# Masked cross-attention followed by a quantised feed-forward block, 32 batches

A Trainium2 kernel in raw Bass, and a series of changes to it. Each change is traced through the code, then its result is given.

The kernel runs 32 batches as pairs, with a prologue, a dynamic loop and, except on Pool, an epilogue on each engine, and places its PSUM work by the slot lists in `PASS`. SP loads context and masks into double-buffered slots `p` and stores results; Pool builds constants, the masked queries, `keys_r` and `masked`. PE does transposes, projections, the products for the row maxima, scores and value products; ACT evacuates part of the banks, sums the masks and computes the exponentials; DVE takes the remaining banks, flags, maxima and quantisation. All order between engines comes from explicit semaphores, most of whose wait values are computed from the batch number. Three shared PSUM banks rotate under `bank_full` and `left_bank`.

## The inputs

The reference program's inputs, by name, type and shape:

~~~text
x: float32 [32, 56, 128]
ctx_1024: float32 [32, 1500, 128]
mask_Bx1xSxS2_ik1: int32 [32, 1, 56, 1500]
L0_xattn_Wq: float32 [128, 128]
L0_xattn_bq: float32 [128]
L0_xattn_Wk: float32 [128, 128]
L0_xattn_bk: float32 [128]
L0_xattn_Wv: float32 [128, 128]
L0_xattn_bv: float32 [128]
L0_xattn_Wo: float32 [128, 128]
L0_xattn_bo: float32 [128]
L0_ffn_w1: float32 [512, 128]
L0_ffn_w2: float32 [128, 512]
~~~

## The kernel

This version passes the check below. Parts that the changes do not touch are left out, as marked.

~~~python
from contextlib import ExitStack
import concourse.bass as bass
from concourse import mybir
F32 = mybir.dt.float32
F32R = mybir.dt.float32r
BF16 = mybir.dt.bfloat16
I32 = mybir.dt.int32
ALU = mybir.AluOpType
ACT = mybir.ActivationFunctionType
AX = mybir.AxisListType
B, SQ, D = 32, 56, 128
SK = 1500
H = 16
HD = D // H
FF = 4 * D
KC = 125
NC = SK // KC
SEG = 4 * KC
NSEG = SK // SEG
RT = 4
HT = H // RT
TR = HT * HD
QH = SQ // 2
UC = HT * QH
TC = 2 * UC
ONE = QH
PAIR = 2 * SQ
NW = NC // 2
NV = H // 2
VT = 4 * HD
VH = 2 * HD
NT = B * SQ // PAIR
BIG = float(2 ** 30)
TURN = (0, 1, 2, 0)
MAGIC = 1.5 * 2 ** 23
EPS = 1e-5
RSQRT_BITS = float(0x5F3759DF)
AHEAD = {"T": 2, "K": 2, "F": 2, "V": 1, "M": 1, "R": 1, "D": -1, "sum": 2, "some": 2, "neg": 1, "own": -1}
NGRP = 4
NBANK = 3
OF_PAIR = "OHGUY"
BANKED = "TKFVMRDOHGUYXQZWB"
TAKEN_BY_DVE = "FMRQZWDBOHUY"
COUNT = {"T": 3, "K": 3, "F": 1, "V": 3, "M": 24, "R": 1, "D": 1}
def order(text):
    tokens = []
    for word in text.split():
        kind = word.rstrip("0123456789")
        n = int(word[len(kind):] or 0)
        tokens += [("M", 3 * n + u) for u in range(3)] if kind == "M" else [(kind, n)]
    return tokens
STEADY = order("""
    own s0 T0 T1 D f0 M0 T2 S1 M1 P0 V0 S2 M2 K0 sum S3 M3 M4 some P1 V1 S4 M5 F K1 S5 M6 M7 neg K2 P2 R V2
""")
def with_more(more, ahead=(-1, 0, 1, 2), base=STEADY):
    at = {order(word)[0]: order(text) for word, text in more.items()}
    out = []
    for slot in base:
        if AHEAD.get(slot[0], 0) in ahead:
            out.append(slot)
        out += at.get(slot, [])
    return out
PROJECT = {"S1": "O", "P0": "rows0", "P1": "rows1"}
FEED_FORWARD = {"f0": "H", "S1": "G", "P0": "hid0", "V0": "hid1", "S3": "hid2", "some": "hid3", "P1": "U", "S4": "Y"}
LEAD = "T0 T1 T2 sum " + " ".join(f"M{n}" for n in range(8)) + " neg R some F K0 K1 K2 V0 V1 V2"
PASS = {
# ... lines 67 to 77 left out
PREVIOUS = {"lead": "open", "first_even": "lead", "first_odd": "first_even", "even": "odd", "odd": "even",
            "last_even": "odd", "last_odd": "last_even", "tail": "last_odd"}
NG = 4
NP = 6
FLAT = {how: [s for s in PASS[how] if s[0] in BANKED] for how in PASS}
def banks(slots):
    bank = {s: (n - len(slots)) % NBANK for n, s in enumerate(slots)}
    return bank
BANK = {how: banks(FLAT[how]) for how in PASS}
def uses(how, bank):
    return sum(b == bank for b in BANK[how].values())
def fills_before(how, i, bank):
    first = sum(uses(h, bank) for h in ("open", "lead", "first_even", "first_odd"))
    body = uses("even", bank) + uses("odd", bank)
    if how in ("even", "odd"):
        return first + (i - 1) * body + (uses("even", bank) if how == "odd" else 0)
    order = ["open", "lead", "first_even", "first_odd", None, "last_even", "last_odd", "tail"]
    return sum((B // 2 - 2) * body if h is None else uses(h, bank) for h in order[:order.index(how)])
def before(how, slot):
    bank, at = BANK[how][slot], FLAT[how].index(slot)
    here = [s for s in FLAT[how][:at] if BANK[how][s] == bank]
    if here:
        return here[-1], 0
    if how == "open":
        return None, 0
    there = PREVIOUS[how]
    return [s for s in FLAT[there] if BANK[there][s] == bank][-1], 1
def xattn_ffn(nc, x, ctx_in, mask, wq, bq, wk, bk, wv, bv, wo, bo, w1, w2, out):
    es = ExitStack()
    with es:
        def sb(name, shape, dt=F32):
            return es.enter_context(nc.sbuf_tensor(name, shape, dt))
        def sem(name):
            return es.enter_context(nc.semaphore(name))
        ident = sb("ident", [128, 128])
        ident_bf = sb("ident_bf", [128, 128], BF16)
        ones_bf = sb("ones_bf", [128, 128], BF16)
        ones_f = sb("ones_f", [128, 128])
        head_of_row = sb("head_of_row", [128, 2, HT, QH])
        own_query = sb("own_query", [128, QH])
        mask_of = sb("mask_of", [128, 2, HT, QH], F32R)
        wq_sb = sb("wq_sb", [D, D])
        bq_sb = sb("bq_sb", [D, 1])
# ... lines 121 to 128 left out
        every_eight = sb("every_eight", [128, 2 * HD])
        own_half = sb("own_half", [128, 2])
        bo_sb = sb("bo_sb", [PAIR, D])
        w1_sb = sb("w1_sb", [128, 4, D])
        w2_sb = sb("w2_sb", [D, FF])
        w1t = sb("w1t", [D, FF], BF16)
        w2t = sb("w2t", [128, 4, D], BF16)
        wsum = sb("wsum", [128, 2])
        wscale = sb("wscale", [128, 2])
        wrecip = sb("wrecip", [128, 2])
        wtern = sb("wtern", [128, 2, FF])
        wtern_bf = sb("wtern_bf", [128, 2, FF], BF16)
        x_rows = sb("x_rows", [PAIR, NT, D])
        xn = sb("xn", [PAIR, 2, 4, D])
        xn_stat = sb("xn_stat", [PAIR, 12, 4])
        xnt = sb("xnt", [D, 2, 4 * PAIR])
        q_all = sb("q_all", [D, B * SQ])
        ctx_sb = sb("ctx_sb", [KC, 2, NC, D])
        mask_sb = sb("mask_sb", [128, 2, 2, SK], I32)
        ctx_t = sb("ctx_t", [D, 2, SK])
        keys = sb("keys", [D, 2, SK])
        keys_r = sb("keys_r", [D, 2, SK], F32R)
        masked = sb("masked", [128, 2, 2, SK], F32R)
        vals = sb("vals", [KC, NC, NV, 2, VH])
        qry = sb("qry", [D, 2, TC])
        qry_r = sb("qry_r", [D, 2, TC], F32R)
        shift = sb("shift", [128, 2, 2, UC], F32R)
        mask_sum_junk = sb("mask_sum_junk", [128, 2, SEG], BF16)
        mask_sum = sb("mask_sum", [128, 2])
        some_diag = sb("some_diag", [128, 2, QH], BF16)
        q_flag = sb("q_flag", [D, SQ])
        seg_max = sb("seg_max", [UC, 2, RT, NSEG])
        neg_max = sb("neg_max", [UC, 2, RT, 32])
        probs = sb("probs", [KC, NP, RT, TC])
        pv_own = sb("pv_own", [128, 2, SQ])
        recip = sb("recip", [128, 2, SQ])
        attn = sb("attn", [128, 2, 2, SQ])
        row_n = sb("row_n", [PAIR, 1, D])
        row_scaled = sb("row_scaled", [PAIR, D])
        row_q = sb("row_q", [PAIR, D], BF16)
        row_stat = sb("row_stat", [PAIR, 16])
        row_t = sb("row_t", [D, PAIR], BF16)
        gelu = wtern[0:PAIR, 0, :]
        hid_scaled = wtern[0:PAIR, 1, :]
        hid_q = sb("hid_q", [PAIR, FF], BF16)
        hid_stat = sb("hid_stat", [PAIR, 5])
        hid_t = sb("hid_t", [D, FF // D, PAIR], BF16)
        ps_s = es.enter_context(nc.psum_tensor("ps_s", [128, RT, 512], F32))
        ps_v = es.enter_context(nc.psum_tensor("ps_v", [128, 512], F32))
        ps_p = es.enter_context(nc.psum_tensor("ps_p", [128, NBANK, 512], F32))
        x_loaded = [sem("x_loaded0"), sem("x_loaded_rest")]
        wq_loaded = sem("wq_loaded")
        wk_loaded = sem("wk_loaded")
        wv_loaded = sem("wv_loaded")
        wo_loaded = sem("wo_loaded")
# ... lines 184 to 192 left out
        keys_ready = sem("keys_ready")
        keys_rounded = sem("keys_rounded")
        vals_ready = sem("vals_ready")
        mask_biased = sem("mask_biased")
        mask_summed = sem("mask_summed")
        some_diag_ready = sem("some_diag_ready")
        q_flag_ready = sem("q_flag_ready")
# ... lines 200 to 234 left out
        def batch(i, off=0):
            return 2 * i + off, i + off // 2, off % 2
        def later(bt, n):
            b, k, p = bt
            return b + n, k + (p + n) // 2, (p + n) % 2
        def wait(e, semaphore, value):
            if not isinstance(value, int) or value > 0:
                e.wait_ge(semaphore, value)
        ctx_flat = ctx_in.rearrange("b k d -> (b k d)")
# ... lines 244 to 251 left out
        def pair_of(st):
            return st[1] - 1
        def number(slot, st):
            kind, n = slot
            if kind in AHEAD:
                return (st[0] + AHEAD[kind]) * COUNT[kind] + n + 1
            return pair_of(st) + 1 if kind in OF_PAIR else n + 1
        def wait_bank_free(e, slot, how, st):
            last, ago = before(how, slot)
            if last is not None:
                e.wait_ge(left_bank[last[0]], number(last, later(st, -ago)))
        def wait_bank_full(e, slot, how, st):
            k = BANK[how][slot]
            turn = FLAT[how][:FLAT[how].index(slot) + 1]
            e.wait_ge(bank_full[k], fills_before(how, st[1], k) + sum(BANK[how][s] == k for s in turn))
        def steps(e, step):
            step(batch(0, 0), "first_even")
            step(batch(0, 1), "first_odd")
            with e.Fori(1, B // 2 - 1) as i:
                step(batch(i, 0), "even")
                step(batch(i, 1), "odd")
            step(batch(B // 2 - 1, 0), "last_even")
            step(batch(B // 2 - 1, 1), "last_odd")
        block = es.enter_context(nc.Block())
        @block.sync
        def _(sp):
            def load_mask(e, p, at_mask):
                rows = mask_flat[bass.ds(at_mask, SQ * SK)].rearrange("(m i k) -> i m k", m=2, k=SK)
                for t in range(RT):
                    part, cut = mask_sb[TR * t:TR * t + QH, p], SEG * TURN[t]
                    e.dma_start(part[:, :, 0:SK - cut], rows[:, :, cut:SK]).then_inc(mask_loaded[p], 16)
                    if cut:
                        e.dma_start(part[:, :, SK - cut:SK], rows[:, :, 0:cut]).then_inc(mask_loaded[p], 16)
            def load(bt):
                b, k, p = bt
                at_ctx, at_mask = b * (SK * D), b * (SQ * SK)
                turned, taken = NSEG * (b - 1), NSEG * (b - 1)
                if not isinstance(b, int):
                    at_ctx, at_mask = sp.snap(at_ctx), sp.snap(at_mask)
                    turned, taken = sp.snap(turned), sp.snap(taken)
                wait(sp, ctx_t_ready, turned)
                src = ctx_flat[bass.ds(at_ctx, SK * D)].rearrange("(c k d) -> k c d", k=KC, d=D)
                sp.dma_start(ctx_sb[:, p], src).then_inc(ctx_loaded[p], 16)
                if isinstance(b, int) and b < 2:
                    sp.wait_ge(mask_cleared, b + 1)
                wait(sp, mask_biased, taken)
                if isinstance(b, int) and b == 2:
                    sp.wait_ge(mask_summed, 2)
                load_mask(sp, p, at_mask)
            def store(bt):
                t, rows = pair_of(bt), PAIR * D
                at, added = t * rows, t + 1
                if not isinstance(t, int):
                    at, added = sp.snap(at), sp.snap(added)
                sp.wait_ge(out_ready, added)
                src = x_flat[:, bass.ds(t * D if isinstance(t, int) else sp.snap(t * D), D)]
                sp.dma_start(out_flat[bass.ds(at, rows)].rearrange("(r d) -> r d", d=D), src).then_inc(stored, 16)
            def step(bt):
                b, k, p = bt
                loop = not isinstance(b, int)
                if loop or b + 3 < B:
                    load(later(bt, 3))
                if p == 1 and (loop or b > 1):
                    store(bt)
            x_groups = x_v.rearrange("t p d -> p t d")
            sp.dma_start(x_rows[:, 0:4], x_groups[:, 0:4]).then_inc(x_loaded[0], 16)
            sp.dma_start(wq_sb[:], wq).then_inc(wq_loaded, 16)
            sp.dma_start(bq_sb[:], bq.rearrange("(p a) -> p a", a=1)).then_inc(wq_loaded, 16)
            sp.wait_ge(mask_cleared, 1)
            load_mask(sp, 0, 0)
            sp.wait_ge(ctx_loaded[0], 16)
            load(batch(0, 1))
            sp.dma_start(x_rows[:, 4:NT], x_groups[:, 4:NT]).then_inc(x_loaded[1], 16)
            sp.dma_start(wv_sb[:], wv).then_inc(wv_loaded, 16)
            sp.dma_start(w1_sb[:], w1.rearrange("(a p) i -> p a i", p=128)).then_inc(ff_loaded, 16)
            sp.dma_start(w2_sb[:], w2).then_inc(ff_loaded, 16)
            sp.dma_start(wo_sb[:], wo).then_inc(wo_loaded, 16)
            sp.dma_start(bv_sb[:], bv.rearrange("(p a) -> p a", a=1)).then_inc(wo_loaded, 16)
            sp.dma_start(bo_sb[:], bo.rearrange("(a d) -> a d", a=1).to_broadcast([PAIR, D])).then_inc(wo_loaded, 16)
            load(batch(0, 2))
            sp.wait_ge(halves_known, 1)
            for t in range(2):
                for g in range(4):
                    at = VH * (4 * t + g)
                    sp.dma_start(wo_rows[VT * g:VT * g + VH, t, :], wo[at:at + VH, :]).then_inc(wo_rows_loaded, 16)
            step(batch(0, 0))
            step(batch(0, 1))
            with sp.Fori(1, B // 2 - 2) as i:
                step(batch(i, 0))
                step(batch(i, 1))
            for off in range(4):
                step(batch(B // 2 - 2, off))
            store(batch(B // 2, 1))
            sp.wait_ge(stored, 16 * NT)
        N_WQ = 2
        N_WO = 3
        N_WO_ROWS = 8
        N_MASK = RT + sum(c > 0 for c in TURN)
        @block.gpsimd
        def _(pool):
            made = 0
            def put(ins):
                nonlocal made
                made += 1
                ins.then_inc(zeroed, 1)
                pool.wait_ge(zeroed, made)
            put(pool.memset(ident[:], 0.0))
            put(pool.affine_select(out=ident[:], in_=ident[:], compare_op=ALU.not_equal, fill=1.0,
                                   base=0, pattern=[[-1, 128]], channel_multiplier=1))
            put(pool.tensor_copy(ident_bf[:], ident[:]))
            for t in range(RT):
                rows = slice(TR * t, TR * (t + 1))
                put(pool.tensor_copy(own_query[rows], ident[rows, TR * t:TR * t + QH]))
            src = own_query[:].rearrange("p (m a i) -> p m a i", m=1, a=1).to_broadcast([128, 2, HT, QH])
            put(pool.tensor_scalar(mask_of[:], src, -BIG, None, ALU.mult))
            put(pool.memset(ones_f[:], 1.0))
            pool.tensor_copy(ones_bf[:], ones_f[:]).then_inc(consts, 1)
            pool.wait_ge(consts, 1)
            put(pool.memset(head_of_row[:], 1.0))
            for t in range(RT):
                part = head_of_row[TR * t:TR * (t + 1)]
                for base, mult in ((0, 1), (HD - 1, -1)):
                    put(pool.affine_select(out=part, in_=part, compare_op=ALU.is_ge, fill=0.0, base=base,
                                           pattern=[[0, 2], [-HD * mult, HT], [0, QH]], channel_multiplier=mult))
            put(pool.memset(every_eight[:], 1.0))
            for base, mult in ((0, 1), (HD - 1, -1)):
                put(pool.affine_select(out=every_eight[:], in_=every_eight[:], compare_op=ALU.is_ge, fill=0.0,
                                       base=base, pattern=[[-HD * mult, 2 * HD]], channel_multiplier=mult))
            for a in range(2):
                put(pool.tensor_copy(den_of_row[:].rearrange("p (g a r) -> p g a r", g=4, a=2)[:, :, a, :],
                                     ident[:].rearrange("p (g a r) -> p g a r", g=4, a=2)[:, :, 1, :]))
            pool.memset(wo_rows[:], 0.0).then_inc(halves_known, 1)
            def query(bt):
                b, k, p = bt
                pool.wait_ge(q_flag_ready, b + 1)
                for low in range(2):
                    wait(pool, scores_ready[low], 2 * NW * (b - 1))
                src = q_flag[:].rearrange("p (m a i) -> p m a i", m=2, a=1).to_broadcast([D, 2, HT, QH])
                pool.tensor_tensor(qry[:, p].rearrange("p (m a i) -> p m a i", m=2, a=HT), head_of_row[:], src,
                                   ALU.mult).then_inc(qry_ready, 1)
                pool.tensor_tensor(qry_r[:, p].rearrange("p (m a i) -> p m a i", m=2, a=HT), head_of_row[:], src,
                                   ALU.mult).then_inc(qry_ready, 1)
            def round_keys(bt, n):
                b, k, p = bt
                at = slice(n * SEG, (n + 1) * SEG)
                pool.wait_ge(keys_ready, NSEG * b + n + 1)
                pool.tensor_tensor(keys_r[:, p, at], keys[:, p, at], ones_f[:, 0:1].to_broadcast([D, SEG]),
                                   ALU.mult).then_inc(keys_rounded, 1)
            def find_masked(bt):
                b, k, p = bt
                for n in range(NSEG):
                    at = slice(n * SEG, (n + 1) * SEG)
                    if isinstance(b, int) and n == 0:
                        pool.wait_ge(mask_loaded[p], 16 * N_MASK * (k + 1))
                    pool.tensor_scalar(masked[:, p, :, at], mask_sb[:, p, :, at], 0.0, None, ALU.is_equal)\
                        .then_inc(mask_biased, 1)
            def step(bt):
                round_keys(bt, 0)
                round_keys(bt, 1)
                query(bt)
                find_masked(bt)
                round_keys(bt, 2)
            find_masked(batch(0, 0))
            query(batch(0, 0))
            for n in range(NSEG):
                round_keys(batch(0, 0), n)
            step(batch(0, 1))
            step(batch(0, 2))
            pool.wait_ge(xn_ready, NGRP)
            pool.wait_ge(bo_folded, 1)
            bo_b = bo_sb[:].rearrange("p (a d) -> p a d", a=1).to_broadcast([PAIR, NT, D])
            pool.tensor_tensor(x_rows[:], x_rows[:], bo_b, ALU.add).then_inc(bo_added, 1)
            pool.wait_ge(bo_added, 1)
            step(batch(0, 3))
            with pool.Fori(2, B // 2) as i:
                step(batch(i, 0))
                step(batch(i, 1))
        @block.scalar
        def _(act):
            act.dma_start(ctx_sb[:, 0], ctx_flat[0:SK * D].rearrange("(c k d) -> k c d", k=KC, d=D))\
                .then_inc(ctx_loaded[0], 16)
            act.dma_start(wk_sb[:], wk).then_inc(wk_loaded, 16)
            act.dma_start(bk_sb[:], bk.rearrange("(p a) -> p a", a=1)).then_inc(wk_loaded, 16)
            def sum_mask(bt):
                b, k, p = bt
                act.wait_ge(mask_loaded[p], 16 * N_MASK * (k + 1))
                wait(act, some_diag_ready, b)
                for m in range(2):
                    act.activation(mask_sum_junk[:, m], mask_sb[:, p, m, 0:SEG], ACT.Abs,
                                   accum_out=mask_sum[:, m:m + 1]).then_inc(mask_summed, 1)
            def take(slot, how, st):
                kind, n = slot
                b, k, p = later(st, AHEAD.get(kind, 0))
                if kind not in "TKVXG":
                    return
                bank = ps_p[:, BANK[how][slot], :]
                wait_bank_full(act, slot, how, st)
                if kind == "T":
                    act.activation(ctx_t[:, p, n * SEG:(n + 1) * SEG], bank[:, 0:SEG], ACT.Copy)\
                        .then_inc(ctx_t_ready, 1)
                elif kind == "X":
                    if n >= 2:
                        act.wait_ge(q_copied, n - 1)
                    act.activation(xnt[:, n % 2, :], bank[:, 0:4 * PAIR], ACT.Copy).then_inc(xn_copied, 1)
                elif kind == "G":
                    act.activation(gelu, bank[0:PAIR, :], ACT.Gelu, scale=row_stat[:, 13:14]).then_inc(gelu_done, 1)
                elif kind == "K":
                    for low in range(2):
                        wait(act, scores_ready[low], 2 * (NW * (b - 2) + 2 * (n + 1)))
                    act.activation(keys[:, p, n * SEG:(n + 1) * SEG], bank[:, 0:SEG], ACT.Identity,
                                   bias=bk_sb[:, 0:1]).then_inc(keys_ready, 1)
                else:
                    wait(act, pv_done, NSEG * (b - 1) + n + 1)
                    act.activation(vals[:, 4 * n:4 * n + 4, :, 0, :].rearrange("p c v r -> p (c v) r"),
                                   bank[0:KC, :].rearrange("p (v r) -> p v r", r=VH), ACT.Copy)\
                        .then_inc(vals_ready, 1)
            def exps(bt, n):
                b, k, p = bt
                wait(act, pv_done, NSEG * b + (2 * n + 1 - NP) // NG + 1)
                at = 2 * n % NP
                for low in range(2):
                    act.wait_ge(scores_ready[low], 2 * (NW * b + n + 1))
                    src = ps_s[0:KC, 2 * low:2 * low + 2, 0:2 * TC].rearrange("p t (j x) -> p t j x", j=2)
                    dst = probs[:, at:at + 2, 2 * low:2 * low + 2, :].rearrange("p j t x -> p t j x")
                    act.activation(dst, src, ACT.Exp).then_inc(exp_done, 1)
            def sum_weights():
                act.wait_ge(ff_loaded, 32)
                act.activation(wtern[:, 0, :], w1_sb[:].rearrange("p a i -> p (a i)"), ACT.Abs,
                               accum_out=wsum[:, 0:1]).then_inc(wsum_ready, 1)
                act.activation(wtern[:, 1, :], w2_sb[:], ACT.Abs, accum_out=wsum[:, 1:2]).then_inc(wsum_ready, 1)
            def step(bt, how):
                for slot in PASS[how]:
                    kind, n = slot
                    if kind in ("S", "f"):
                        exps(bt, n)
                    elif kind == "sum":
                        sum_mask(later(bt, 2))
                    elif kind == "abs":
                        sum_weights()
                    elif kind in BANKED:
                        take(slot, how, bt)
            act.wait_ge(wk_loaded, 32)
            step(batch(-1, 0), "open")
            step(batch(-1, 1), "lead")
            steps(act, step)
            step(batch(B // 2, 0), "tail")
        @block.tensor
        def _(pe):
            pe.wait_ge(consts, 1)
            def fill(slot, how, st):
# ... lines 502 to 512 left out
                if kind == "W":
                    pe.wait_ge(wtern_ready, n + 1)
                if kind == "V" and n == 0 and how == "lead":
                    pe.wait_ge(wv_loaded, 16)
                if kind == "K" and n == 0 and how == "open":
                    pe.wait_ge(wk_loaded, 32)
                if kind == "D":
# ... lines 520 to 532 left out
                if kind == "Y":
                    pe.wait_ge(hid_t_ready, t + 1)
                if kind == "T" and n == 0:
                    pe.wait_ge(ctx_loaded[p], 16 * (k + 1))
                if kind == "K":
# ... lines 538 to 543 left out
                if kind == "T":
                    for c in range(4):
                        mm = pe.transpose(bank[:, c * KC:(c + 1) * KC], ctx_sb[:, p, 4 * n + c, :],
                                          ident[0:KC, 0:KC])
                elif kind == "K":
                    mm = pe.matmul(bank[:, 0:SEG], wk_sb[:], ctx_t[:, p, n * SEG:(n + 1) * SEG], start=True, stop=True)
                elif kind == "V":
                    for c in range(4):
                        at = (4 * n + c) * KC
                        mm = pe.matmul(bank[0:KC, c * D:(c + 1) * D], ctx_t[:, p, at:at + KC], wv_sb[:],
                                       start=True, stop=True)
                elif kind == "F":
                    mm = pe.matmul(bank[:, 0:SQ], ones_bf[:], some_diag[:].rearrange("p m i -> p (m i)"),
                                   start=True, stop=True)
                elif kind == "R":
                    for m in range(2):
                        mm = pe.transpose(bank[:, m * UC:(m + 1) * UC], neg_max[:, m].rearrange("p t r -> p (t r)"),
                                          ident[0:UC, 0:UC])
                elif kind == "X":
                    for r in range(4):
                        mm = pe.transpose(bank[:, r * PAIR:(r + 1) * PAIR], xn[:, n % 2, r, :], ident[0:PAIR, 0:PAIR])
                elif kind == "Q":
                    mm = pe.matmul(bank[:, 0:4 * PAIR], wq_sb[:], xnt[:, n % 2, :], start=True, stop=True)
                elif kind == "Z":
                    mm = pe.matmul(bank[:, 0:2], ones_f[:], wsum[:], start=True, stop=True)
                elif kind == "W":
                    for a in range(4):
# ... lines 571 to 579 left out
                elif kind == "B":
                    mm = pe.matmul(bank[0:PAIR, 0:D], ones_f[:, 0:PAIR], wo_bv[:], start=True, stop=True)
                elif kind == "H":
                    mm = pe.transpose(bank.bitcast(BF16)[:, 0:PAIR], row_q[:], ident_bf[0:PAIR, 0:PAIR])
# ... lines 584 to 594 left out
            def maxima(how, st, units):
# ... lines 596 to 598 left out
                for s in range(NSEG):
                    if 2 * RT * s in units:
                        pe.wait_ge(keys_rounded, NSEG * b + s + 1)
                        pe.wait_ge(mask_biased, NSEG * (b + 1))
                for n in units:
                    wait_bank_free(pe, ("M", n), how, st)
                for first in (True, False):
                    for n in units:
                        (s, m), t = divmod(n // RT, 2), n % RT
                        bank = ps_p[0:UC, BANK[how]["M", n], 0:SEG]
                        rows = slice(TR * t, TR * (t + 1)) if first else slice(TR * t, TR * t + QH)
                        if first:
                            pe.matmul(bank, qry_r[rows, p, UC * m:UC * (m + 1)],
                                      keys_r[rows, p, s * SEG:(s + 1) * SEG], start=True, stop=False)
                        else:
                            at = (s - TURN[t]) % NSEG * SEG
                            pe.matmul(bank, mask_of[rows, m].rearrange("p a i -> p (a i)"),
                                      masked[rows, p, m, at:at + SEG], start=False, stop=True)\
                                .then_inc(bank_full[BANK[how]["M", n]], 1)
            def open_scores(bt, n):
                b, k, p = bt
                wait(pe, exp_done, 2 * (NW * b + n))
                for j in range(2):
                    for t in range(RT):
                        rows, at = slice(TR * t, TR * (t + 1)), (2 * n + j) * KC
                        pe.matmul(ps_s[0:KC, t, TC * j:TC * (j + 1)], keys[rows, p, at:at + KC], qry[rows, p, :],
                                  start=(j == 0), stop=False, skip_group_check=True)
            def close_scores(bt, n):
# ... lines 627 to 652 left out
            def step(bt, how):
                for slot in PASS[how]:
                    kind, n = slot
                    if kind == "S":
                        open_scores(bt, n)
                        close_scores(bt, n)
                    elif kind == "s":
                        open_scores(bt, n)
                    elif kind == "f":
                        close_scores(bt, n)
                    elif kind == "M":
                        if n % 3 == 0:
                            maxima(how, bt, range(n, n + 3))
                    elif kind == "P":
                        values(bt, n)
                    elif kind in BANKED:
                        fill(slot, how, bt)
# ... lines 670 to 674 left out
        def _(dve):
            def chain(semaphore, passed):
                count = 0
                def link(*linked):
                    nonlocal count
                    for ins in linked:
                        ins.then_inc(semaphore, 1)
                    count += len(linked)
                    dve.wait_ge(semaphore, passed + count)
                return link
            def statistics(link, src, st, tiles, room=None):
                link(*[dve.bn_stats(st[:, 0:6, t], src[:, t, :]) for t in range(tiles)])
                if room is not None:
# ... lines 688 to 699 left out
            def norm_group(g):
                dve.wait_ge(x_loaded[min(g, 1)], 16)
                if g > 1:
                    dve.wait_ge(xn_copied, g - 1)
                statistics(chain(group_step, 20 * g), x_rows[:, 4 * g:4 * g + 4, :], xn_stat[:], 4)
                for r in range(4):
                    ins = dve.tensor_scalar(xn[:, g % 2, r, :], x_rows[:, 4 * g + r, :], xn_stat[:, 6, r:r + 1],
                                            xn_stat[:, 11, r:r + 1], ALU.subtract, ALU.mult)
                ins.then_inc(xn_ready, 1)
            def quantise_rows(st, part):
                t = pair_of(st)
                rs = row_stat[:].rearrange("p (s a) -> p s a", a=1)
# ... lines 712 to 732 left out
            hid_done = 0
            def quantise_hidden(st, part):
                nonlocal hid_done
                t = pair_of(st)
# ... lines 737 to 739 left out
                def link(ins):
                    nonlocal hid_done
                    hid_done += 1
                    ins.then_inc(hid_step, 1)
                    dve.wait_ge(hid_step, 5 * t + hid_done)
# ... lines 745 to 754 left out
                else:
                    dve.tensor_scalar(hid_q[:], hid_scaled, MAGIC, None, ALU.subtract).then_inc(hid_q_ready, 1)
            def find_some(bt):
                b, k, p = bt
                dve.wait_ge(mask_summed, 2 * (b + 1))
                for m in range(2):
                    ins = dve.tensor_scalar(some_diag[:, m, :], own_query[:], mask_sum[:, m:m + 1], 0.5,
                                            ALU.mult, ALU.is_gt)
                ins.then_inc(some_diag_ready, 1)
            def take(slot, how, st):
# ... lines 765 to 786 left out
                elif kind == "Q":
                    wait_bank_full(dve, slot, how, st)
                    dve.tensor_scalar(q_all[:, n * 4 * PAIR:(n + 1) * 4 * PAIR], bank[:, 0:4 * PAIR],
                                      bq_sb[:, 0:1], float(HD) ** -0.5, ALU.add, ALU.mult).then_inc(q_copied, 1)
                elif kind == "Z":
                    wait_bank_full(dve, slot, how, st)
# ... lines 793 to 801 left out
                elif kind == "W":
                    wait_bank_full(dve, slot, how, st)
                    dst = (w1t[:], w2t[:].rearrange("p a o -> p (a o)"))[n]
                    dve.tensor_scalar(dst, bank.bitcast(BF16)[:, 0:FF], -1.0, None, ALU.max).then_inc(wt_copied, 1)
                elif kind == "D":
                    if p == 0:
# ... lines 808 to 810 left out
                    dve.wait_ge(norm_step, b + 1)
                    dve.tensor_tensor(attn[:, :, p, :], pv_own[:], recip[:], ALU.mult).then_inc(attn_ready, 1)
                elif kind == "B":
                    wait_bank_full(dve, slot, how, st)
                    dve.tensor_tensor(bo_sb[:], bank[0:PAIR, 0:D], bo_sb[:], ALU.add).then_inc(bo_folded, 1)
                elif kind == "O":
# ... lines 817 to 820 left out
                    else:
                        rows = x_rows[:, t, :]
                    dve.tensor_tensor(rows, bank[0:PAIR, 0:D], rows, ALU.add).then_inc(x1_ready, 1)
                elif kind == "H":
                    wait_bank_full(dve, slot, how, st)
# ... lines 826 to 831 left out
                elif kind == "Y":
# ... lines 833 to 837 left out
                    dve.scalar_tensor_tensor(out=rows, in0=bank[0:PAIR, 0:D], scalar=hid_stat[:, 4:5], in1=rows,
                                             op0=ALU.mult, op1=ALU.add).then_inc(out_ready, 1)
            def turn_max(bt):
                b, k, p = bt
                dve.wait_ge(seg_done, COUNT["M"] * (b + 1))
                dve.tensor_reduce(neg_max[:, :, :, ONE], seg_max[:], AX.X, ALU.max, negate=True).then_inc(neg_max_ready, 1)
            def own_values(bt):
                b, k, p = bt
                half = [ps_v[:, 0:2 * PAIR].rearrange("p (t m j i) -> p t m j i", t=2, m=2, j=2)[:, :, :, j, :] for j in range(2)]
                own = pv_own[:].rearrange("p t (m i) -> p t m i", m=2)
                dve.wait_ge(pv_done, NSEG * (b + 1))
                wait(dve, attn_ready, b)
                dve.tensor_scalar(own, half[0], own_half[:, 0:1], None, ALU.mult).then_inc(pv_half, 1)
                dve.wait_ge(pv_half, b + 1)
                dve.scalar_tensor_tensor(out=own, in0=half[1], scalar=own_half[:, 1:2], in1=own,
                                         op0=ALU.mult, op1=ALU.add).then_inc(pv_taken, 1)
            def step(st, how):
                for slot in PASS[how]:
                    kind, n = slot
                    if kind == "own":
                        own_values(later(st, -1))
                    elif kind == "some":
                        find_some(later(st, 2))
                    elif kind == "neg":
                        turn_max(later(st, 1))
                    elif kind == "rows":
                        quantise_rows(st, n)
                    elif kind == "hid":
                        quantise_hidden(st, n)
                    elif kind == "norm":
                        norm_group(n)
                    elif kind in TAKEN_BY_DVE:
                        take(slot, how, st)
            for p in range(2):
                dve.memset(mask_sb[:, p], 0).then_inc(mask_cleared, 1)
            dve.memset(neg_max[:], 0.0)
            norm_group(0)
# ... lines 875 to 880 left out
            dve.wait_ge(wo_loaded, 16 * N_WO)
            dve.tensor_scalar(wo_bv[:], wo_sb[:], bv_sb[:, 0:1], None, ALU.mult).then_inc(wo_scaled, 1)
            dve.wait_ge(halves_known, 1)
            dve.tensor_reduce(own_half[:], every_eight[:].rearrange("p (x j) -> p j x", j=2), AX.X, ALU.add)\
# ... lines 885 to 888 left out
_INS = ["x", "ctx_1024", "mask_Bx1xSxS2_ik1", "L0_xattn_Wq", "L0_xattn_bq", "L0_xattn_Wk", "L0_xattn_bk",
        "L0_xattn_Wv", "L0_xattn_bv", "L0_xattn_Wo", "L0_xattn_bo", "L0_ffn_w1", "L0_ffn_w2"]
_OUTS = [((B, SQ, D), "float32")]
def kernel(**inputs):
# ... lines 893 to 898 left out
    for name in _INS:
        a = _np.ascontiguousarray(inputs[name])
        arrays[f"in_{name}_dram"] = a
        args.append(nc.dram_tensor(f"in_{name}_dram", a.shape, _mybir.dt.from_np(a.dtype), kind="ExternalInput").ap())
    for i, (shape, dtype) in enumerate(_OUTS):
        dt = _mybir.dt.from_np(_np.dtype(dtype))
        args.append(nc.dram_tensor(f"out_{i}_dram", shape, dt, kind="ExternalOutput").ap())
# ... lines 906 to 910 left out
~~~

## The check

Each version is built for the chip and then run in the instruction-level simulator with its race detector on. The run must end, and the outputs must be finite and agree with the reference within bounds. A version can fail by a data race (a PSUM bank conflict among them), a semaphore race, a deadlock, NaN or inf, wrong values, a read of memory that it has not written, or a refusal by the build. The simulator fills memory that was never written with NaN and refuses most reads of bytes that still belong to an earlier tile.

## Change 1, to the kernel above

~~~diff
--- before.py
+++ after.py
@@ -153,7 +153,7 @@
         qry = sb("qry", [D, 2, TC])
         qry_r = sb("qry_r", [D, 2, TC], F32R)
         shift = sb("shift", [128, 2, 2, UC], F32R)
-        mask_sum_junk = sb("mask_sum_junk", [128, 2, SEG], BF16)
+        mask_sum_junk = sb("mask_sum_junk", [128, SEG], BF16)
         mask_sum = sb("mask_sum", [128, 2])
         some_diag = sb("some_diag", [128, 2, QH], BF16)
         q_flag = sb("q_flag", [D, SQ])
@@ -295,8 +295,6 @@
                 if isinstance(b, int) and b < 2:
                     sp.wait_ge(mask_cleared, b + 1)
                 wait(sp, mask_biased, taken)
-                if isinstance(b, int) and b == 2:
-                    sp.wait_ge(mask_summed, 2)
                 load_mask(sp, p, at_mask)
             def store(bt):
                 t, rows = pair_of(bt), PAIR * D
@@ -359,20 +357,18 @@
             put(pool.affine_select(out=ident[:], in_=ident[:], compare_op=ALU.not_equal, fill=1.0,
                                    base=0, pattern=[[-1, 128]], channel_multiplier=1))
             put(pool.tensor_copy(ident_bf[:], ident[:]))
-            for t in range(RT):
-                rows = slice(TR * t, TR * (t + 1))
-                put(pool.tensor_copy(own_query[rows], ident[rows, TR * t:TR * t + QH]))
-            src = own_query[:].rearrange("p (m a i) -> p m a i", m=1, a=1).to_broadcast([128, 2, HT, QH])
-            put(pool.tensor_scalar(mask_of[:], src, -BIG, None, ALU.mult))
             put(pool.memset(ones_f[:], 1.0))
             pool.tensor_copy(ones_bf[:], ones_f[:]).then_inc(consts, 1)
             pool.wait_ge(consts, 1)
             put(pool.memset(head_of_row[:], 1.0))
             for t in range(RT):
-                part = head_of_row[TR * t:TR * (t + 1)]
+                part, at = head_of_row[TR * t:TR * (t + 1)], slice(TR * t, TR * (t + 1))
                 for base, mult in ((0, 1), (HD - 1, -1)):
                     put(pool.affine_select(out=part, in_=part, compare_op=ALU.is_ge, fill=0.0, base=base,
                                            pattern=[[0, 2], [-HD * mult, HT], [0, QH]], channel_multiplier=mult))
+                put(pool.tensor_copy(own_query[at], ident[at, TR * t:TR * t + QH]))
+            src = own_query[:].rearrange("p (m a i) -> p m a i", m=1, a=1).to_broadcast([128, 2, HT, QH])
+            put(pool.tensor_scalar(mask_of[:], src, -BIG, None, ALU.mult))
             put(pool.memset(every_eight[:], 1.0))
             for base, mult in ((0, 1), (HD - 1, -1)):
                 put(pool.affine_select(out=every_eight[:], in_=every_eight[:], compare_op=ALU.is_ge, fill=0.0,
@@ -395,14 +391,17 @@
                 b, k, p = bt
                 at = slice(n * SEG, (n + 1) * SEG)
                 pool.wait_ge(keys_ready, NSEG * b + n + 1)
-                pool.tensor_tensor(keys_r[:, p, at], keys[:, p, at], ones_f[:, 0:1].to_broadcast([D, SEG]),
-                                   ALU.mult).then_inc(keys_rounded, 1)
+                if not isinstance(b, int):
+                    pool.snap(b + 1)
+                pool.tensor_copy(keys_r[:, p, at], keys[:, p, at]).then_inc(keys_rounded, 1)
             def find_masked(bt):
                 b, k, p = bt
                 for n in range(NSEG):
                     at = slice(n * SEG, (n + 1) * SEG)
-                    if isinstance(b, int) and n == 0:
+                    if n == 0:
                         pool.wait_ge(mask_loaded[p], 16 * N_MASK * (k + 1))
+                        if not isinstance(b, int):
+                            pool.snap(b + 1)
                     pool.tensor_scalar(masked[:, p, :, at], mask_sb[:, p, :, at], 0.0, None, ALU.is_equal)\
                         .then_inc(mask_biased, 1)
             def step(bt):
@@ -437,7 +436,7 @@
                 act.wait_ge(mask_loaded[p], 16 * N_MASK * (k + 1))
                 wait(act, some_diag_ready, b)
                 for m in range(2):
-                    act.activation(mask_sum_junk[:, m], mask_sb[:, p, m, 0:SEG], ACT.Abs,
+                    act.activation(mask_sum_junk[:], mask_sb[:, p, m, 0:SEG], ACT.Abs,
                                    accum_out=mask_sum[:, m:m + 1]).then_inc(mask_summed, 1)
             def take(slot, how, st):
                 kind, n = slot
~~~

The change gives `mask_sum_junk` one segment for both halves, drops the `mask_summed` wait from `load`, moves the `own_query` and `mask_of` writes later, rounds keys with `tensor_copy`, and extends `find_masked`'s `mask_loaded` wait to the loop. Two things are to be checked: whether `sum_mask` has read batch 0 from `mask_sb` before batch 2 lands there, and whether consecutive writes of `mask_sum_junk` are ordered.

For batch 2, `load` has `p` = 0 and `taken` = `NSEG * (b - 1)` = 3. Its mask DMAs now stand behind `ctx_t_ready` >= 3, raised by ACT's "T" copies, and `mask_biased` >= 3, raised by `find_masked(batch(0, 0))`, which waits only for the mask load. Neither counts `sum_mask`'s two reads of slot 0, so this overwrite is unordered.

Another conflict comes before it. In `sum_mask` the loop `for m in range(2)` issues two activations, and both now write the whole of `mask_sum_junk[:]`. `wait(act, some_diag_ready, b)` stands ahead of the loop and is skipped for batch 0; between the two activations there is no wait. The page "ScalarE: Activation LUTs" of the Trainium skill says that back-to-back ACTIVATEs overlap, so issue order does not finish the first write.

The second activation directly follows the first, while SP's load stands behind two waits and its `ctx_sb` DMA. `find_some`, reader of the moved `own_query`, needs both sums. The sums use separate `mask_sum` columns, so the junk collision breaks the detector's rule and does not by itself alter them on a chip.

Verdict: it fails with a data race.

Result: the version failed with a data race.

~~~text
RaceCondition: Single-core race (core 0)
WRITE(mask_sum_junk) without proper synchronization with prior op WRITE(mask_sum_junk) which is Activation instruction #8, but this WRITE is only synchronized with Activation instructions through #4.
Prior Instruction I-410 : ACT Activation wait:S[mask_loaded0]>=96 out=[dt.bfloat16@mask_sum_junk_set:[[500, 128], [1, 500]], dt.float32@mask_sum_set:[[2, 128], [1, 1]]] in=[dt.int32@mask_sb_set:[[6000, 128], [1, 500]], 0, 1, 0] func=ActivationFunctionType.Abs  update:S[mask_summed]++1
Current Instruction I-411 : ACT Activation out=[dt.bfloat16@mask_sum_junk_set:[[500, 128], [1, 500]], dt.float32@mask_sum_set+1:[[2, 128], [1, 1]]] in=[dt.int32@mask_sb_set+1500:[[6000, 128], [1, 500]], 0, 1, 0] func=ActivationFunctionType.Abs  update:S[mask_summed]++1
~~~

## Change 2, to the kernel above

~~~diff
--- before.py
+++ after.py
@@ -395,8 +395,9 @@
                 b, k, p = bt
                 at = slice(n * SEG, (n + 1) * SEG)
                 pool.wait_ge(keys_ready, NSEG * b + n + 1)
-                pool.tensor_tensor(keys_r[:, p, at], keys[:, p, at], ones_f[:, 0:1].to_broadcast([D, SEG]),
-                                   ALU.mult).then_inc(keys_rounded, 1)
+                if not isinstance(b, int):
+                    pool.snap(b + 1)
+                pool.tensor_copy(keys_r[:, p, at], keys[:, p, at]).then_inc(keys_rounded, 1)
             def find_masked(bt):
                 b, k, p = bt
                 for n in range(NSEG):
~~~

The change makes `round_keys` write `keys_r` with `tensor_copy` instead of a multiplication by ones, and adds a `pool.snap(b + 1)` when `b` is a loop value. Two things are to be checked: whether `tensor_copy` from `keys` leaves `keys_r` in the F32R form that `maxima` needs, and whether the added snap leaves the `keys_ready` wait and Pool's registers valid in every iteration.

`keys` is allocated as F32 and `keys_r` as F32R. The multiplication took `ones_f[:, 0:1]`, filled with 1.0, so each product was the key itself, and the conversion came from writing an F32R output. `tensor_copy` reads the same `keys[:, p, at]` and writes the same `keys_r[:, p, at]`. Pool's copy converts to the type of its output: `pool.tensor_copy(ident_bf[:], ident[:])` takes F32 into BF16. `maxima` therefore still multiplies F32R `qry_r` by F32R `keys_r`.

`pool.wait_ge(keys_ready, NSEG * b + n + 1)` stands unchanged ahead of the copy. ACT raises `keys_ready` once per segment, so batch 4, segment 0 waits for 13. One instruction replaces one and keeps `.then_inc(keys_rounded, 1)`, so `maxima` still counts three per batch.

The snap runs only for a loop `b`, inside `pool.Fori(2, B // 2)`. It forms `b + 1` as a value that is assigned to no name; it writes neither the loop counter nor a semaphore nor a tensor. The wait is built from `b` itself, so each iteration waits on its own count.

Verdict: it passes the check.

Result: the version passed the check.

## Change 3, to the kernel above

~~~diff
--- before.py
+++ after.py
@@ -401,8 +401,10 @@
                 b, k, p = bt
                 for n in range(NSEG):
                     at = slice(n * SEG, (n + 1) * SEG)
-                    if isinstance(b, int) and n == 0:
+                    if n == 0:
                         pool.wait_ge(mask_loaded[p], 16 * N_MASK * (k + 1))
+                        if not isinstance(b, int):
+                            pool.snap(b + 1)
                     pool.tensor_scalar(masked[:, p, :, at], mask_sb[:, p, :, at], 0.0, None, ALU.is_equal)\
                         .then_inc(mask_biased, 1)
             def step(bt):
~~~

The change makes `find_masked` wait on `mask_loaded` for loop batches as well as for constant ones, and adds a `pool.snap(b + 1)` in the loop. Two things are to be checked: whether the count `16 * N_MASK * (k + 1)` is reached for each loop batch without `load` depending on that same `find_masked`, and whether the added snap leaves Pool's registers and loop values valid.

`N_MASK` is `RT` plus the two nonzero entries of `TURN`, 6, so one batch's mask adds 6 x 16 = 96 to `mask_loaded[p]`. Batch 2k + p is load number k + 1 of its slot, which makes the total 96(k + 1), the awaited value. SP's `load(later(bt, 3))` carries on through batch 31, so slot totals reach 1536, which is what k = 15 asks for.

The load of batch b waits for `mask_biased` >= 3(b - 1), that is, `find_masked` up to batch b - 2, and for `ctx_t_ready` >= 3(b - 1), the context turns up to b - 2. The turns of b - 2 belong to pass b - 4, as "T" has `AHEAD` 2, and the "M" slots of that pass, with `AHEAD` 1, need `mask_biased` through batch b - 3. None of this needs `find_masked` of b, so no circle closes. The slot's next load, b + 2, needs 3(b + 1), which includes all three increments of batch b; no later DMA can fill up the count early.

`pool.snap(b + 1)` runs once per loop batch, under `n == 0`. Its value is given to no name, and it changes neither the loop counter nor a semaphore. The wait uses `k` directly, and the `tensor_scalar` after it is unchanged.

Verdict: it passes the check.

Result: the version passed the check.

## Change 4, to the kernel above

~~~diff
--- before.py
+++ after.py
@@ -295,8 +295,6 @@
                 if isinstance(b, int) and b < 2:
                     sp.wait_ge(mask_cleared, b + 1)
                 wait(sp, mask_biased, taken)
-                if isinstance(b, int) and b == 2:
-                    sp.wait_ge(mask_summed, 2)
                 load_mask(sp, p, at_mask)
             def store(bt):
                 t, rows = pair_of(bt), PAIR * D
~~~

The change removes from `load` the wait on `mask_summed` that preceded the mask load of batch 2. Two things are to be checked: whether both activations of `sum_mask` for batch 0 have finished reading `mask_sb` before `load_mask` writes batch 2 there, and whether the remaining `mask_biased` wait orders each later mask load after all reads of the slot it overwrites.

For batch 2, `load` has `p` = 0, the slot of batch 0, and `turned` = `taken` = `NSEG * (b - 1)` = 3. On ACT, `sum_mask` reads `mask_sb[:, p, m, 0:SEG]` of batch 0 in two activations and raises `mask_summed` with each. The waits that remain count other work: `ctx_t_ready` counts the "T" copies, and in both printed slot lists, `STEADY` and `LEAD`, `T2` stands before `sum`; `mask_biased` counts Pool's `find_masked`. Neither holds the six DMAs of `load_mask` back until those two activations have read.

In Pool's `step`, `query(bt)` with its wait on `q_flag_ready` comes before `find_masked(bt)`. For batch 0 the order is reversed: `find_masked(batch(0, 0))` is called ahead of `query(batch(0, 0))`, and its only wait is `mask_loaded[p]` >= 96, the same count on which `sum_mask` starts.

So `mask_biased` can reach 3 while ACT has yet to finish reading. Batch 2's mask is then written over rows of `mask_sb` that batch 0's sum still reads, with nothing ordering the two.

Verdict: it fails with a data race.

Result: the version failed with a data race.

~~~text
RaceCondition: Single-core race (core 0)
WRITE(mask_sb) without proper synchronization with prior op READ(mask_sb) which is Activation instruction #8, but this WRITE is only synchronized with Activation instructions through #6. The current op is SDMA packets on HWDGE queue of SP (qSPDynamicHW) engines 0,1,2,3,4,5,6,7,8,9,10,11,12,13 (#24 on engine 0).
Prior Instruction I-404 : ACT Activation wait:S[mask_loaded0]>=96 out=[dt.bfloat16@mask_sum_junk_set:[[1000, 128], [1, 500]], dt.float32@mask_sum_set:[[2, 128], [1, 1]]] in=[dt.int32@mask_sb_set:[[6000, 128], [1, 500]], 0, 1, 0] func=ActivationFunctionType.Abs  update:S[mask_summed]++1
[cut]
~~~
